# A change to a kernel

A Trainium2 kernel in raw Bass. Each change is traced through the code before it is run; then its result is given, and at the end why.

## The inputs

From the reference program:

~~~python
kernel_name = 'mk_hybrid_d1_jaxref_r8_cb97f6'
~~~

The reference program's inputs, by name, type and shape:

~~~text
L0_attn_a_x: float32 [8, 512, 128]
L0_attn_a_wq: float32 [128, 128]
L0_attn_a_bq: float32 [128]
L0_attn_a_wk: float32 [128, 128]
L0_attn_a_bk: float32 [128]
L0_attn_a_wv: float32 [128, 128]
L0_attn_a_bv: float32 [128]
L0_attn_a_wp: float32 [128, 128]
L0_attn_a_bp: float32 [128]
L0_attn_b_W_attn: float32 [128, 384]
L0_attn_b_b_attn: float32 [384]
L0_attn_b_W_proj: float32 [128, 128]
L0_attn_b_b_proj: float32 [128]
L0_ffn_Wq: float32 [128, 512]
L0_ffn_Wk: float32 [128, 512]
L0_ffn_Ws: float32 [128, 40]
L0_ffn_Wd: float32 [128, 40]
L0_ffn_Wv: float32 [5, 128, 64]
L0_ffn_Wo: float32 [5, 64, 128]
~~~

## The kernel

This version passes the check below. Parts that the changes do not touch are left out, as marked.

~~~python
import numpy as np
import concourse.bass as bass
from concourse import mybir
from contextlib import ExitStack
def attention_and_mixture(nc, x, wa, wp, ba, bv, bp, tab, wqk, wgv, wo, ident_in, mask_in, out):
    F32, F32R, BF = mybir.dt.float32, mybir.dt.float32r, mybir.dt.bfloat16
    ALU, ACT, AX = mybir.AluOpType, mybir.ActivationFunctionType, mybir.AxisListType
    B, T, C = x.shape
    P = 128
    NT = T // P
    ROUNDS = wa.shape[0]
    UNITS = ROUNDS * B
    LAST = UNITS + 3
    EPS = 1e-5
    HA, DA = 16, C // 16
    GA = 4
    SA = HA // GA
    SCALE_A = float(1.0 / np.sqrt(np.float32(DA)))
    SPLITS_Q = (0, 1, 0, 1, 2, 0)
    SPLITS_K = (0, 0, 1, 1, 0, 2)
    NSP = len(SPLITS_Q)
    ROWS_P1 = 96
    ROWS_P2 = ROWS_P1 + 2
    HF, DF, E = 8, 64, wo.shape[0] // 64
    GF = 2
    SF = HF // GF
    SCALE_F = float(DF) ** -0.5
    PAIRS = HF // 2
    NG = 2 * HF * E
    NX = E * DF
    ZCH = [(0, 128), (128, 256), (256, NX)]
# ... lines 32 to 40 left out
    NA_B = len(BANKS_A1)
    NF_B = GF * NT
    ctx = ExitStack()
    with ctx:
        def sb(name, shape, dt=F32):
            return ctx.enter_context(nc.sbuf_tensor(name, shape, dt))
        def pb(name, dt=F32):
            return ctx.enter_context(nc.psum_tensor(name, [P, 512], dt))
        class Signal:
            def __init__(self, name, per, unit=1, times=UNITS):
                self.sem = ctx.enter_context(nc.semaphore(name))
                self.per, self.unit, self.times = per, unit, times
                self.first = per * unit
            def at(self, j, n, lag=0):
                value = j * self.first + ((1 - lag) * self.per + n) * self.unit
                return min(max(value, 0), (self.times + 1) * self.first)
        ident = sb("ident", [P, P])
# ... lines 58 to 64 left out
        tab_s = sb("tab_s", [P, 2, T])
        xl = sb("xl", [P, NT, C])
        xr = sb("xr", [P, NT, C])
        xn = sb("xn", [P, NT, C])
        xnT = sb("xnT", [C, T])
# ... lines 70 to 74 left out
        parts = sb("parts", [P, 2, 3, T], BF)
        Qs = sb("Qs", [ROWS_P2, HA, T], BF)
        Ks = sb("Ks", [ROWS_P2, HA, T], BF)
        Vs = sb("Vs", [P, NT, HA, DA + 1])
        nmaxA = sb("nmaxA", [P, HA, NT])
        nmb = sb("nmb", [P, 2, GA, NT], BF)
        mrowA = sb("mrowA", [2 * GA * NT, P], BF)
        PT = sb("PT", [P, 2, NA_B, 512])
# ... lines 83 to 86 left out
        res = sb("res", [P, NT, C])
        wqk_s = sb("wqk_s", [P, 2 * HF * DF])
        wgv_s = sb("wgv_s", [P, NG + NX])
        wo_s = sb("wo_s", [P, 3, C])
        Qf = sb("Qf", [P, PAIRS, T])
        Kf = sb("Kf", [P, PAIRS, T])
        Pq = sb("Pq", [P, 2, GF * NT, T])
        gate = sb("gate", [P, E, NT, 2 * HF])
        xv = sb("xv", [P, NT, NX])
        beaten_by = sb("beaten_by", [P, E, NT, 2 * HF], BF)
        wv_s = sb("wv_s", [P, E, NT, HF])
# ... lines 98 to 106 left out
        Z = sb("Z", [P, NT, E, DF])
        ztmp = sb("ztmp", [P, 2, NT, E, DF])
        maskf = ztmp[:, 0, 0, 0:2, :].rearrange("p a b -> p (a b)")
        VBUF = 4
        vtmp = ztmp[:, :, :, :, :].rearrange("p b t e d -> p (b t e d)")[:, 0:VBUF * HF * DF].rearrange(
            "p (j h d) -> p j h d", j=VBUF, h=HF)
        ZT = parts[:, :, :, :].rearrange("p q c t -> p (q c t)").bitcast(F32).rearrange("p (c t) -> p c t", c=3)
        S1 = [pb("S1a"), pb("S1b"), pb("S1c")]
        S2 = [pb("S2a"), pb("S2b")]
        Y = pb("Y")
# ... lines 117 to 125 left out
                   "YT0", "A q",
                   "YT1", "A k",
                   "YT2",
                   "YT3", "A v", "A out",
                   "YT4", "F gate0", "F gate2", "F q0", "F q1",
                   "YT5", "F q2", "F q3"]
        N_BANKS = [NA_B] * SA + [NF_B] * SF
        NS = SA + SF
        STEPS = NA_B
        F_STEPS = [(6, 8), (6, 9), (7, 6), (7, 8)]
        V_STEPS = [(s, b) for s, bs in ((1, (8, 9)), (2, (1, 3, 5, 8)), (3, (0, 2, 4, 7)), (4, (0, 1, 3, 4, 5, 6, 7)),
                                        (5, (0, 1, 2)))
                   for b in bs]
        N1 = sum(N_BANKS)
        AHEAD = 2
        BEFORE2 = [sum(N_BANKS[:s]) for s in range(NS)]
        BEFORE1 = [sum(N_BANKS[i % NS] for i in range(AHEAD, AHEAD + s)) for s in range(NS)]
        m0_filled = Signal("m0_filled", len(M0_USES), times=LAST)
        m0_drained = Signal("m0_drained", len(M0_USES), times=LAST)
        m1_filled = Signal("m1_filled", len(M1_USES), times=LAST)
        m1_drained = Signal("m1_drained", len(M1_USES), times=LAST)
        s1_filled = Signal("s1_filled", N1, times=LAST)
        s1_read = Signal("s1_read", SA * NA_B, times=LAST)
        s2_filled = Signal("s2_filled", N1, times=LAST)
        exps_done = Signal("exps_done", N1, times=LAST)
        y_filled = Signal("y_filled", NS, times=LAST)
        y_copied = Signal("y_copied", NS, times=LAST)
        NSET = 6
        consts_loaded = Signal("consts_loaded", NSET, 16)
        x_copied = Signal("x_copied", B, 16)
        consts_cast = Signal("consts_cast", 2)
        dve_init = Signal("dve_init", 6)
        xlA_loaded = Signal("xlA_loaded", 1, 16)
        xrA_loaded = Signal("xrA_loaded", 3, 16)
        xrF_loaded = Signal("xrF_loaded", 1, 16)
        resA_stored = Signal("resA_stored", 1, 16)
        resF_stored = Signal("resF_stored", 1, 16)
        wa_loaded = Signal("wa_loaded", 4, 16)
        scattered = Signal("scattered", 2 * NSP, 16)
        rowsA_in = Signal("rowsA_in", 2 * SA, 16)
        maxF_ready = Signal("maxF_ready", SF * NF_B)
        expF_done = Signal("expF_done", SF * NF_B)
        resA_ready = Signal("resA_ready", 1)
        resF_ready = Signal("resF_ready", 1)
        varA_ready = Signal("varA_ready", 1)
        varF_ready = Signal("varF_ready", 1)
        rstdA_ready = Signal("rstdA_ready", 1)
        rstdF_ready = Signal("rstdF_ready", 1)
        xnA_ready = Signal("xnA_ready", 1)
        xnF_ready = Signal("xnF_ready", 1)
        rot_ready = Signal("rot_ready", 2)
        part0_ready = Signal("part0_ready", 2)
        rest1_ready = Signal("rest1_ready", 2)
        part1_ready = Signal("part1_ready", 2)
        part2_ready = Signal("part2_ready", 2)
        nmb_ready = Signal("nmb_ready", SA)
        masked = Signal("masked", SA * NA_B)
        sig_e = Signal("sig_e", 1)
        v_mult = Signal("v_mult", NT * E)
# ... lines 185 to 194 left out
        def bank(use):
            return M0 if use in M0_USES else M1
        def is_full(use):
            return (m0_filled if use in M0_USES else m1_filled).sem
        def is_free(use):
            return (m0_drained if use in M0_USES else m1_drained).sem
        def filled(k, use, lag=0):
            uses, signal = (M0_USES, m0_filled) if use in M0_USES else (M1_USES, m1_filled)
            return signal.sem, signal.at(k, uses.index(use) + 1, lag)
        def drained(k, use, lag=0):
            uses, signal = (M0_USES, m0_drained) if use in M0_USES else (M1_USES, m1_drained)
            return signal.sem, signal.at(k, uses.index(use) + 1, lag)
        def free_for(k, use, lag=0):
            uses, signal = (M0_USES, m0_drained) if use in M0_USES else (M1_USES, m1_drained)
            return signal.sem, signal.at(k, uses.index(use), lag)
        def s1_free(k, n):
            if n <= 0:
                return (s1_read.sem, s1_read.at(k, n, 0))
            slot = max(i for i in range(NS) if BEFORE1[i] < n)
            group, b = (slot + AHEAD) % NS, n - BEFORE1[slot]
            if group >= SA:
                return expF_done.sem, expF_done.at(k, (group - SA) * NF_B + b, 2)
            done = sum(N_BANKS[(i + AHEAD) % NS] for i in range(slot) if (i + AHEAD) % NS < SA) + b
            return s1_read.sem, s1_read.at(k, done)
        def parts_of(j):
            return dict(a=0 <= j - 1 < UNITS, f=0 <= j - 2 < UNITS, f_end=0 <= j - 3 < UNITS, a_prep=0 <= j < UNITS,
                        f_prep=0 <= j - 1 < UNITS)
        block = ctx.enter_context(nc.Block())
        @block.sync
        def _(sp):
            for s in (xlA_loaded, xrA_loaded, xrF_loaded, resA_stored, resF_stored, wa_loaded, scattered,
                      rowsA_in):
                sp.sem_inc(s.sem, s.first)
            for b in range(B):
                sp.dma_start(out[b], x[b]).then_inc(x_copied.sem, 16)
            sp.dma_start(ident[:, :], ident_in).then_inc(consts_loaded.sem, 16)
            sp.dma_start(maskf, mask_in).then_inc(consts_loaded.sem, 16)
            sp.dma_start(wqk_s[:, :], wqk).then_inc(consts_loaded.sem, 16)
            sp.dma_start(wgv_s[:, :], wgv).then_inc(consts_loaded.sem, 16)
            sp.dma_start(wo_s[:, 0:2, :], wo[0:256, :].rearrange("(c p) n -> p c n", p=P)).then_inc(consts_loaded.sem, 16)
            sp.dma_start(wo_s[0:NX - 256, 2, :], wo[256:NX, :]).then_inc(consts_loaded.sem, 16)
            sp.wait_ge(x_copied.sem, 16 * B)
            sp.wait_ge(dve_init.sem, dve_init.per)
            def stream(u):
                return out[u % B].rearrange("(t p) c -> p t c", p=P)
            def iteration(j, a, f, f_end, a_prep, f_prep):
                def rows(group):
                    sp.wait_ge(*drained(j, f"rows{group}"))
                    for i in range(2):
                        sp.dma_start(Qs[ROWS_P1 + i:ROWS_P1 + i + 1, GA * group:GA * group + GA, :],
                                     mrowA[i * GA * NT:(i + 1) * GA * NT, :]).then_inc(rowsA_in.sem, 16)
                if f_end:
                    sp.wait_ge(resA_ready.sem, resA_ready.at(j, 1, 2))
                    sp.dma_start(xr[:, :, :], stream(j - 3)).then_inc(xrF_loaded.sem, 16)
                if a:
                    rows(1)
                if a_prep:
                    sp.wait_ge(xnA_ready.sem, xnA_ready.at(j, 1, 1))
                    sp.wait_ge(resF_stored.sem, resF_stored.at(j, 1, 4))
                    sp.dma_start(xl[:, :, :], stream(j)).then_inc(xlA_loaded.sem, 16)
                    sp.wait_ge(*drained(j, "A v", 1))
                    for dst, src in ((wa_s, wa), (ba_s, ba), (bv_s, bv), (tab_s, tab)):
                        dst = dst[:, :] if len(dst.shape) == 2 else dst[:, :, :]
                        sp.dma_start(dst, src[j // B]).then_inc(wa_loaded.sem, 16)
                if a:
                    rows(2)
                if f_end:
                    sp.wait_ge(resF_ready.sem, resF_ready.at(j, 1, 3))
                    sp.dma_start(stream(j - 3), res[:, :, :]).then_inc(resF_stored.sem, 16)
                if a:
                    sp.wait_ge(resF_ready.sem, resF_ready.at(j, 1, 3))
                    sp.wait_ge(resA_ready.sem, resA_ready.at(j, 1, 2))
                    sp.dma_start(xr[:, :, :], stream(j - 1)).then_inc(xrA_loaded.sem, 16)
                    sp.dma_start(wp_s[:, :], wp[(j - 1) // B]).then_inc(xrA_loaded.sem, 16)
                    sp.dma_start(bp_s[:, :], bp[(j - 1) // B]).then_inc(xrA_loaded.sem, 16)
                    rows(3)
                if a_prep:
                    sp.wait_ge(s2_filled.sem, s2_filled.at(j, BEFORE2[SA]))
                    for qk, (dst, order) in enumerate(((Qs, SPLITS_Q), (Ks, SPLITS_K))):
                        sp.wait_ge(part2_ready.sem, part2_ready.at(j, qk + 1))
                        for r in range(NSP):
                            sp.dma_start(dst[DA * r:DA * r + DA, :, :],
                                         parts[:, qk, order[r], :]).then_inc(scattered.sem, 16)
                if a:
                    sp.wait_ge(resA_ready.sem, resA_ready.at(j, 1, 1))
                    sp.dma_start(stream(j - 1), res[:, :, :]).then_inc(resA_stored.sem, 16)
                if a_prep:
                    rows(0)
            for j in range(LAST):
                iteration(j, **parts_of(j))
            sp.wait_ge(resF_stored.sem, resF_stored.at(UNITS - 1, 1))
        @block.tensor
        def _(pe):
            for s in (m0_filled, m1_filled, s1_filled, s2_filled, y_filled):
                pe.sem_inc(s.sem, s.first)
            pe.wait_ge(consts_loaded.sem, 16 * NSET)
            pe.wait_ge(dve_init.sem, dve_init.per)
            pe.wait_ge(consts_cast.sem, consts_cast.per)
            def iteration(j, a, f, f_end, a_prep, f_prep):
                def skip(use):
                    pe.wait_ge(*free_for(j, use))
                    pe.sem_inc(is_full(use), 1)
                    pe.sem_inc(is_free(use), 1)
                def pass1(slot, b):
                    group, n = (slot + AHEAD) % NS, BEFORE1[slot] + b + 1
                    t = S1[(n - 1) % len(S1)]
                    if group >= SA and b % GF:
                        return
                    if not (a if slot < 2 else f if slot < 6 else a_prep):
                        if b == 0:
                            pe.wait_ge(*s1_free(j, n - 1))
                            pe.sem_inc(s1_filled.sem, N_BANKS[group])
                            if group < SA:
                                pe.sem_inc(s1_read.sem, N_BANKS[group])
                        return
                    if group == 0 and b == 0:
                        pe.wait_ge(scattered.sem, scattered.at(j, 2 * NSP))
                    if group == SA and b == 0:
                        pe.wait_ge(*drained(j, "F q3", 1))
                        pe.wait_ge(*drained(j, "F k3", 1))
                    pe.wait_ge(*s1_free(j, (n if group < SA else n + 1) - len(S1)))
                    if group < SA:
                        for h, qt, col in BANKS_A1[b]:
                            hh, keys = GA * group + h, (qt + 1) * P
                            nc.tensor.matmul(t[:, col:col + keys], Qs[0:ROWS_P1, hh, qt * P:keys],
                                             Ks[0:ROWS_P1, hh, 0:keys], start=True, stop=False)
                            last = nc.tensor.matmul(t[:, col + qt * P:col + keys], identb[:, :], maskb[:, :],
                                                    start=False, stop=True)
                        last.then_inc(s1_filled.sem, 1)
                    else:
                        pair, qt = group - SA, b // GF
                        for h in range(GF):
                            own = slice(DF * h, DF * h + DF)
                            nc.tensor.matmul(S1[(n - 1 + h) % len(S1)][:, :], Qf[own, pair, qt * P:qt * P + P],
                                             Kf[own, pair, :], start=True, stop=True).then_inc(s1_filled.sem, 1)
                def pass2(slot, b):
                    n = BEFORE2[slot] + b + 1
                    t = S2[(n - 1) % len(S2)]
                    if not (a if slot < SA else f):
                        if b == 0:
                            pe.wait_ge(exps_done.sem, exps_done.at(j, n - 1))
                            pe.sem_inc(s2_filled.sem, N_BANKS[slot])
                            pe.sem_inc(exps_done.sem, N_BANKS[slot])
                        return
                    if b == 0 and slot < SA:
                        pe.wait_ge(rowsA_in.sem, rowsA_in.at(j, 2 * slot + 2, 1))
                    pe.wait_ge(exps_done.sem, exps_done.at(j, n - len(S2)))
                    if slot < SA:
                        for h, kt, col in BANKS_A2[b]:
                            hh = GA * slot + h
                            last = nc.tensor.matmul(t[:, col:col + T - kt * P], Ks[0:ROWS_P2, hh, kt * P:kt * P + P],
                                                    Qs[0:ROWS_P2, hh, kt * P:T], start=True, stop=True)
                    else:
                        pe.wait_ge(expF_done.sem, expF_done.at(j, NF_B * (slot - SA) + b + 1, 2))
                        for kt in range(NT):
                            last = nc.tensor.transpose(t[:, kt * P:kt * P + P], Pq[:, slot % 2, b, kt * P:kt * P + P],
                                                       ident[:, :])
                    last.then_inc(s2_filled.sem, 1)
                def has_values(slot):
                    return f_end if slot == 0 else a if slot <= SA else f
                def values(slot, kt):
                    group = (slot - 1) % NS
                    if not has_values(slot):
                        if kt == 0:
                            pe.wait_ge(y_copied.sem, y_copied.at(j, slot))
                            pe.sem_inc(y_filled.sem, 1)
                            pe.sem_inc(y_copied.sem, 1)
                        return
                    if kt == 0:
                        pe.wait_ge(y_copied.sem, y_copied.at(j, slot))
                    if group < SA:
                        through = max(b for b in range(NA_B) if any(t <= kt for _, t, _ in BANKS_A2[b]))
                        pe.wait_ge(masked.sem, masked.at(j, NA_B * group + through + 1, 1))
                        if kt == 0:
                            if group == 0:
                                pe.wait_ge(*drained(j, "A v", 1))
                        for h in range(GA):
                            b, col = next((b, c) for b in range(NA_B) for hh, t, c in BANKS_A2[b] if (hh, t) == (h, kt))
                            last = nc.tensor.matmul(Y[32 * h:32 * h + DA + 1, kt * P:T], Vs[:, kt, GA * group + h, :],
                                                    PT[:, group % 2, b, col:col + T - kt * P],
                                                    start=(kt == 0), stop=(kt == NT - 1), tile_position=(0, 32 * h))
                    else:
                        if kt == 0:
                            pe.wait_ge(exps_done.sem, exps_done.at(j, BEFORE2[slot]))
                        if group == SA:
                            pe.wait_ge(v_acc.sem, v_acc.at(j, (E - 1) * (kt + 1), 2))
                        for h in range(GF):
                            last = nc.tensor.matmul(Y[DF * h:DF * h + DF, :], Vf[:, kt, GF * (group - SA) + h, :],
                                                    PT[:, group % 2, NT * h + kt, :],
                                                    start=(kt == 0), stop=(kt == NT - 1))
                    if kt == NT - 1:
                        last.then_inc(y_filled.sem, 1)
                def rows(group):
                    use = f"rows{group}"
                    if not (a_prep if group == 0 else a):
                        return skip(use)
                    pe.wait_ge(*free_for(j, use))
                    t = bank(use)
                    pe.wait_ge(nmb_ready.sem, nmb_ready.at(j, group + 1, 1 if group else 0))
                    nc.tensor.transpose(t[:, :].bitcast(BF)[0:2 * GA * NT, 0:P],
                                        nmb[:, :, :, :].rearrange("p j h t -> p (j h t)"),
                                        identb[:, :]).then_inc(is_full(use), 1)
# ... lines 397 to 428 left out
                def a_project_values():
                    if not a_prep:
                        return skip("A v")
                    pe.wait_ge(*free_for(j, "A v"))
                    t = bank("A v")
                    for i in range(NT):
                        last = nc.tensor.matmul(t[:, i * C:(i + 1) * C], xnT[:, i * P:(i + 1) * P], wa_s[:, 4, :],
                                                start=True, stop=True)
                    last.then_inc(is_full("A v"), 1)
# ... lines 438 to 446 left out
                def a_output():
                    if not a:
                        return skip("A out")
                    pe.wait_ge(xrA_loaded.sem, xrA_loaded.at(j, 3, 1))
                    pe.wait_ge(*drained(j, "A yNT"))
                    pe.wait_ge(*free_for(j, "A out"))
                    t = bank("A out")
                    for i in range(NT):
                        last = nc.tensor.matmul(t[:, i * C:(i + 1) * C], yT[:, i * P:(i + 1) * P], wp_s[:, :],
                                                start=True, stop=True)
                    last.then_inc(is_full("A out"), 1)
                def f_project(p):
                    for i, use in enumerate((f"F q{p}", f"F k{p}")):
                        if not f_prep:
                            skip(use)
                            continue
                        pe.wait_ge(*free_for(j, use))
                        t = bank(use)
                        w0 = i * HF * DF + p * P
                        nc.tensor.matmul(t[:, :], wqk_s[:, w0:w0 + P], xnT[:, :], start=True,
                                         stop=True).then_inc(is_full(use), 1)
                def f_gates(i):
                    use = f"F gate{i}"
                    if not f_prep:
                        return skip(use)
                    pe.wait_ge(*free_for(j, use))
                    if i == 0:
                        pe.wait_ge(*drained(j, "F xnT"))
                    t = bank(use)
                    nc.tensor.matmul(t[:, 0:NG + NX], xnT[:, i * P:(i + 1) * P], wgv_s[:, :],
                                     start=True, stop=True).then_inc(is_full(use), 1)
                def z_transposes(c):
                    use = f"ZT{c}"
                    if not f_end:
                        return skip(use)
                    if c == 0:
                        pe.wait_ge(z_acc.sem, z_acc.at(j, HF - 1, 3))
                    lo, hi = ZCH[c]
                    pe.wait_ge(*free_for(j, use))
                    t = bank(use)
                    for i in range(NT):
                        zi = Z[:, i, :, :].rearrange("p e d -> p (e d)")
                        last = nc.tensor.transpose(t[0:hi - lo, i * P:(i + 1) * P], zi[:, lo:hi], ident[:, :])
                    last.then_inc(is_full(use), 1)
                def f_output():
                    if not f_end:
                        return skip("F out")
                    pe.wait_ge(*drained(j, "ZT2"))
                    pe.wait_ge(*drained(j, "ZT1"))
                    pe.wait_ge(*free_for(j, "F out"))
                    t = bank("F out")
                    for i in range(NT):
                        for c, (lo, hi) in enumerate(ZCH):
                            last = nc.tensor.matmul(t[:, i * C:(i + 1) * C], ZT[0:hi - lo, c, i * P:(i + 1) * P],
                                                    wo_s[0:hi - lo, c, :], start=(c == 0), stop=(c == 2))
                    last.then_inc(is_full("F out"), 1)
                for slot in range(NS):
                    for b in range(STEPS):
                        if b < N_BANKS[(slot + AHEAD) % NS]:
                            pass1(slot, b)
                        if b < N_BANKS[slot]:
                            pass2(slot, b)
                        if b in (3, 7):
                            values(slot, b // 2 - 1)
                            values(slot, b // 2)
                        at = (slot, b)
                        if b == 0:
                            value_transposes(slot)
                        if at == (2, 4):
                            xn_transposes("A xnT", a_prep)
                        if at == (2, 6):
                            a_project("A q")
                        if at == (2, 7):
                            a_project("A qp")
                        if at == (3, 4):
                            a_project("A k")
                            a_project("A kp")
                        if at == (5, 3):
                            a_project_values()
                        if at == (5, 2):
                            a_y_transposes()
                        if at == (5, 4):
                            a_output()
                        if at == (6, 1):
                            xn_transposes("F xnT", f_prep)
                        if b == 3 and (slot + 1) % NS < SA:
                            rows((slot + 1) % NS)
                        if at == (6, 5):
                            f_gates(0)
                            f_gates(1)
                        if at == (6, 6):
# ... lines 538 to 550 left out
        def _(act):
            for s in (exps_done, expF_done, y_copied, part0_ready, part1_ready, sig_e):
                act.sem_inc(s.sem, s.first)
            act.wait_ge(consts_loaded.sem, 16 * NSET)
            nc.scalar.activation(identb[:, :], ident[:, :], ACT.Copy).then_inc(consts_cast.sem, 1)
            nc.scalar.activation(maskb[:, :], maskf, ACT.Copy).then_inc(consts_cast.sem, 1)
            def iteration(j, a, f, f_end, a_prep, f_prep):
                def drain(use, dst, src):
                    act.wait_ge(*filled(j, use))
                    nc.scalar.activation(dst, src, ACT.Copy).then_inc(is_free(use), 1)
# ... lines 561 to 574 left out
                def exps_f(slot, b):
# ... lines 576 to 580 left out
                    nc.scalar.activation(Pq[:, g % 2, b, :], S1[(n - 1) % len(S1)][:, :], ACT.Exp,
                                         bias=nmaxF[:, GF * g + h, qt:qt + 1],
                                         accum_out=denF[:, qt, GF * g + h:GF * g + h + 1]).then_inc(expF_done.sem, 1)
                def rows(group):
                    if not (a_prep if group == 0 else a):
                        return
                    act.wait_ge(rowsA_in.sem, rowsA_in.at(j, 2 * group, 1 if group else 0))
                    drain(f"rows{group}", mrowA[:, :], bank(f"rows{group}")[:, :].bitcast(BF)[0:2 * GA * NT, 0:P])
                def part0(qk):
                    act.wait_ge(rot_ready.sem, rot_ready.at(j, qk + 1))
                    if qk == 0:
                        act.wait_ge(scattered.sem, scattered.at(j, 0))
                    nc.scalar.activation(parts[:, qk, 0, :], rot, ACT.Copy).then_inc(part0_ready.sem, 1)
                def part1(qk):
                    act.wait_ge(rest1_ready.sem, rest1_ready.at(j, qk + 1))
                    nc.scalar.activation(parts[:, qk, 1, :], rot2, ACT.Copy).then_inc(part1_ready.sem, 1)
                def f_copies(p):
                    act.wait_ge(expF_done.sem, expF_done.at(j, NF_B * (p + 1), 2))
                    act.wait_ge(*filled(j, f"F q{p}"))
                    nc.scalar.activation(Qf[:, p, :], bank(f"F q{p}")[:, :], ACT.Copy,
                                         scale=SCALE_F).then_inc(is_free(f"F q{p}"), 1)
                    drain(f"F k{p}", Kf[:, p, :], bank(f"F k{p}")[:, :])
                def f_gates(i):
                    use = f"F gate{i}"
                    if i == 0:
                        act.wait_ge(v_mult.sem, v_mult.at(j, v_mult.per, 2))
                    act.wait_ge(*filled(j, use))
                    nc.scalar.activation(gate[:, :, i, :], bank(use)[:, 0:NG].rearrange("p (e g) -> p e g", e=E), ACT.Copy)
                    nc.scalar.activation(xv[:, i, :], bank(use)[:, NG:NG + NX], ACT.Copy).then_inc(is_free(use), 1)
                for slot in range(NS):
                    for b in range(STEPS):
# ... lines 612 to 621 left out
                        if b == 3 and (slot + 1) % NS < SA:
                            rows((slot + 1) % NS)
                        if at == (2, 5) and a_prep:
                            act.wait_ge(*filled(j, "A v", 1))
# ... lines 626 to 635 left out
                            f_copies(F_STEPS.index(at))
                        if at == (6, 5) and f_prep:
                            f_gates(0)
                            f_gates(1)
                        if at == (6, 6) and f_prep:
                            f_gates(2)
                            f_gates(3)
                        if at == (1, 9) and f_end:
                            for c in range(3):
                                lo, hi = ZCH[c]
                                if c == 0:
                                    act.wait_ge(scattered.sem, scattered.at(j, 0))
                                drain(f"ZT{c}", ZT[0:hi - lo, c, :], bank(f"ZT{c}")[0:hi - lo, :])
                        if at == (6, 7) and f_prep:
                            act.wait_ge(*drained(j, "F gate2"))
                            act.wait_ge(*drained(j, "F gate3"))
                            nc.scalar.activation(wv_s[:, :, :, :].rearrange("p e t h -> p (e t) h"),
                                                 gate[:, :, :, 0:HF].rearrange("p e t h -> p (e t) h"),
                                                 ACT.Exp, scale=-1.0).then_inc(sig_e.sem, 1)
            for j in range(LAST):
                iteration(j, **parts_of(j))
        @block.vector
        def _(dve):
            for s in (m0_drained, m1_drained, s1_read, maxF_ready, resA_ready, resF_ready, varA_ready, varF_ready, xnA_ready,
                      xnF_ready, rot_ready, nmb_ready, v_mult, z_mult, lnA_chain, lnF_chain, maxA_chain,
                      normA_chain, pick_chain, mix_chain):
                dve.sem_inc(s.sem, s.first)
            nc.vector.memset(Qs[:, :, :], 0.0).then_inc(dve_init.sem, 1)
            nc.vector.memset(Ks[:, :, :], 0.0).then_inc(dve_init.sem, 1)
            nc.vector.memset(Y[:, :], 0.0).then_inc(dve_init.sem, 1)
            nc.vector.memset(Vs[:, :, :, :], 1.0).then_inc(dve_init.sem, 1)
            nc.vector.memset(minus_half[:, :], -0.5).then_inc(dve_init.sem, 1)
            dve.wait_ge(dve_init.sem, 5)
            nc.vector.memset(Ks[ROWS_P1:ROWS_P2, :, :], 1.0).then_inc(dve_init.sem, 1)
            dve.wait_ge(dve_init.sem, dve_init.per)
            def iteration(j, a, f, f_end, a_prep, f_prep):
                def variances(src, chain, var_ready, lag):
                    for i in range(NT):
                        last = nc.vector.bn_stats(stats[:, i, :], src[:, i, :])
                    last.then_inc(chain.sem, 1)
                    dve.wait_ge(chain.sem, chain.at(j, 1, lag))
                    for i in range(NT):
                        last = nc.vector.bn_aggr(mv[:, i, :], stats[:, i, :])
                    last.then_inc(chain.sem, 1)
                    dve.wait_ge(chain.sem, chain.at(j, 2, lag))
                    nc.vector.tensor_scalar(var_eps[:, :], mv[:, :, 1], EPS, None, ALU.add).then_inc(var_ready.sem, 1)
                def normalise(src, rstd_ready, xn_ready, lag):
                    dve.wait_ge(rstd_ready.sem, rstd_ready.at(j, 1, lag))
                    for i in range(NT):
                        last = nc.vector.tensor_scalar(xn[:, i, :], src[:, i, :], mv[:, i, 0:1], rstd[:, i:i + 1],
                                                       ALU.subtract, ALU.mult)
                    last.then_inc(xn_ready.sem, 1)
                def rotate(qk, half):
                    use = (("A q", "A qp"), ("A k", "A kp"))[qk][half]
                    if qk == 0 and half == 0:
                        dve.wait_ge(wa_loaded.sem, wa_loaded.at(j, 4))
                    if qk and half == 0:
                        dve.wait_ge(part2_ready.sem, part2_ready.at(j, 1))
                    dve.wait_ge(*filled(j, use))
                    nc.vector.scalar_tensor_tensor((rot, rot2)[half], bank(use)[:, :],
                                                   ba_s[:, 2 * qk + half:2 * qk + half + 1], tab_s[:, half, :],
# ... lines 697 to 701 left out
                def a_values():
                    dve.wait_ge(y_filled.sem, y_filled.at(j, SA + 1))
                    dve.wait_ge(*filled(j, "A v"))
                    nc.vector.tensor_tensor(
                        Vs[:, :, :, 0:DA], bank("A v")[:, :].rearrange("p (t h d) -> p t h d", t=NT, h=HA),
                        bv_s[:, :].rearrange("p (h d) -> p h d", h=HA).unsqueeze(1).broadcast_to([P, NT, HA, DA]),
                        ALU.add).then_inc(is_free("A v"), 1)
                def maxima(slot, b):
                    group, n = (slot + AHEAD) % NS, BEFORE1[slot] + b + 1
                    dve.wait_ge(s1_filled.sem, s1_filled.at(j, n))
                    t = S1[(n - 1) % len(S1)]
                    if group < SA:
                        segs = BANKS_A1[b]
                        h0, qt0, _ = segs[0]
                        if len(segs) == 2 and segs[1][1] == qt0:
                            last = nc.vector.tensor_reduce(nmaxA[:, GA * group + h0:GA * group + h0 + 2, qt0],
                                                           t[:, :].rearrange("p (h k) -> p h k", h=2), AX.X, ALU.max,
                                                           negate=True)
                        else:
                            for h, qt, col in segs:
                                last = nc.vector.tensor_reduce(nmaxA[:, GA * group + h, qt:qt + 1],
                                                               t[:, col:col + (qt + 1) * P], AX.X, ALU.max, negate=True)
                        last.then_inc(s1_read.sem, 1)
                    else:
                        qt, h = divmod(b, GF)
                        nc.vector.tensor_reduce(nmaxF[:, GF * (group - SA) + h, qt:qt + 1], t[:, :], AX.X, ALU.max,
                                                negate=True).then_inc(maxF_ready.sem, 1)
                def split_maxima(group, lag):
                    slot = (group - AHEAD) % NS
                    if group == 1:
                        dve.wait_ge(s1_read.sem, s1_read.at(j, SA * NA_B, 1))
                    else:
                        dve.wait_ge(s1_read.sem, s1_read.at(j, NA_B * ((group + 2) % SA + 1)))
                    before = (group - 1) % SA
                    dve.wait_ge(*filled(j, f"rows{before}", 1 if group == 1 else 0))
                    src = nmaxA[:, GA * group:GA * group + GA, :]
                    nc.vector.tensor_copy(nmb[:, 0, :, :], src).then_inc(maxA_chain.sem, 1)
                    dve.wait_ge(maxA_chain.sem, maxA_chain.at(j, group + 1, lag))
                    nc.vector.tensor_tensor(nmb[:, 1, :, :], src, nmb[:, 0, :, :], ALU.subtract).then_inc(nmb_ready.sem, 1)
# ... lines 741 to 749 left out
                def a_output():
                    dve.wait_ge(outA_chain.sem, outA_chain.at(j, 1, 1))
                    dve.wait_ge(*filled(j, "A out"))
                    flat = res[:, :, :].rearrange("p t c -> p (t c)")
                    nc.vector.tensor_tensor(flat, bank("A out")[:, :], flat, ALU.add).then_inc(resA_ready.sem, 1)
                    dve.wait_ge(resA_ready.sem, resA_ready.at(j, 1, 1))
                    dve.sem_inc(is_free("A out"), 1)
# ... lines 757 to 770 left out
                def f_count(half):
                    dve.wait_ge(pick_chain.sem, pick_chain.at(j, 1, 1))
                    n = E * NT * HF
                    by = beaten_by[:, :, :, :].rearrange("p e t g -> p (e t g)")
                    beats = cmp_[:, :, :, :].rearrange("p b a g -> p (a g) b")
                    with nc.allow_low_precision(reason="counts of at most 4 are exact in bfloat16"):
                        nc.vector.tensor_reduce(by[:, n * half:n * half + n], beats[:, n * half:n * half + n, :],
                                                AX.X, ALU.add).then_inc(pick_chain.sem, 1)
# ... lines 779 to 804 left out
                def f_mix_weights():
                    dve.wait_ge(expF_done.sem, expF_done.at(j, expF_done.per, 2))
                    nc.vector.reciprocal(recF[:, :, :], denF[:, :, :]).then_inc(mix_chain.sem, 1)
                    dve.wait_ge(mix_chain.sem, mix_chain.at(j, 1, 2))
# ... lines 809 to 813 left out
                def f_mix(g, h, lag):
                    if h == 0:
                        if g == 0:
                            dve.wait_ge(mix_chain.sem, mix_chain.at(j, 2, lag))
                        dve.wait_ge(*filled(j, f"YT{SA + g}"))
                    y = bank(f"YT{SA + g}")[:, :].rearrange("p (t h d) -> p t h d", t=NT, h=GF)
                    hh = GF * g + h
                    if hh == 1:
                        dve.wait_ge(v_acc.sem, v_acc.at(j, v_acc.per, lag))
                    if hh > 2:
                        dve.wait_ge(z_acc.sem, z_acc.at(j, hh - 2, lag))
                    nc.vector.tensor_tensor(ztmp[:, hh % 2, :, :, :] if hh else Z[:, :, :, :],
                                            y[:, :, h:h + 1, :].broadcast_to([P, NT, E, DF]),
                                            wz[:, :, :, hh].rearrange("p e t -> p t e").unsqueeze(3).broadcast_to([P, NT, E, DF]),
                                            ALU.mult).then_inc(z_mult.sem, 1)
                    if h == GF - 1:
                        dve.wait_ge(z_mult.sem, z_mult.at(j, GF * g + GF, lag))
                        dve.sem_inc(is_free(f"YT{SA + g}"), 1)
                def f_output():
                    dve.wait_ge(xrF_loaded.sem, xrF_loaded.at(j, 1, 3))
                    dve.wait_ge(resA_stored.sem, resA_stored.at(j, 1, 2))
                    dve.wait_ge(*filled(j, "F out"))
                    nc.vector.tensor_tensor(res[:, :, :].rearrange("p t c -> p (t c)"), bank("F out")[:, :],
                                            xr[:, :, :].rearrange("p t c -> p (t c)"), ALU.add).then_inc(resF_ready.sem, 1)
                    dve.wait_ge(resF_ready.sem, resF_ready.at(j, 1, 3))
                    dve.sem_inc(is_free("F out"), 1)
                for slot in range(NS):
                    nxt = (slot + 1) % NS
                    if nxt < SA and (a if nxt else a_prep):
                        split_maxima(nxt, 1 if nxt else 0)
                    for b in range(STEPS):
                        if b < N_BANKS[(slot + AHEAD) % NS] and (a if slot < 2 else f if slot < 6 else a_prep):
                            maxima(slot, b)
                        at = (slot, b)
                        if b in (1, 3) and slot in (0, 1, 6, 7) and (f if slot > 1 else f_end):
                            if (slot, b) == (6, 1):
                                f_mix_weights()
                            f_mix((slot - 2) % NS - SA, b // 2, 3 if slot < 2 else 2)
                        if at == (1, 6) and a_prep:
                            dve.wait_ge(xlA_loaded.sem, xlA_loaded.at(j, 1))
                            variances(xl, lnA_chain, varA_ready, 0)
                        if at in ((2, 6), (2, 7), (3, 5), (3, 6)) and a_prep:
                            rotate(*divmod(((2, 6), (2, 7), (3, 5), (3, 6)).index(at), 2))
                        if at == (1, 9) and a_prep:
                            normalise(xl, rstdA_ready, xnA_ready, 0)
                        if at == (5, 9) and f_prep:
                            normalise(res, rstdF_ready, xnF_ready, 1)
                        if at == (5, 3) and a_prep:
                            a_values()
                        if at == (5, 5) and a:
                            a_output()
                        if at in ((6, 7), (6, 8)) and f_prep:
                            for e in ((0, 1), (2, 3, 4))[b - 7]:
                                f_compare(e)
                        if at in ((6, 9), (7, 0)) and f_prep:
                            f_count(slot - 6)
                        if at in ((7, 1), (7, 2), (7, 9)) and f_prep:
                            f_sigmoid((1, 2, 9).index(b))
                        if at in V_STEPS and f:
                            f_value_product(*divmod(V_STEPS.index(at), E))
                        if at == (2, 1) and f_end:
                            f_output()
                        if at == (5, 7) and f_prep:
                            variances(res, lnF_chain, varF_ready, 1)
                        if b == 0 and 2 <= slot < 2 + SA and a:
                            a_norm(slot - 2)
            for j in range(LAST):
                iteration(j, **parts_of(j))
        @block.gpsimd
        def _(pool):
            for s in (rstdA_ready, rstdF_ready, outA_chain, rest1_ready, part2_ready, masked, v_acc, z_acc):
                pool.sem_inc(s.sem, s.first)
            pool.wait_ge(dve_init.sem, dve_init.per)
            def iteration(j, a, f, f_end, a_prep, f_prep):
                def mask(slot, b):
                    pool.wait_ge(exps_done.sem, exps_done.at(j, BEFORE2[slot] + b + 1))
                    tiles = PT[:, slot % 2, b, :].rearrange("p (k c) -> p k c", c=P)
                    if len(BANKS_A2[b]) == 2:
                        v, pattern = tiles[:, 0::BANKS_A2[b][1][2] // P, :], [[0, 2], [1, P]]
                    else:
                        v, pattern = tiles[:, 0, :], [[1, P]]
                    last = nc.gpsimd.affine_select(out=v, in_=v, compare_op=ALU.is_ge, fill=0.0, base=0,
                                                   pattern=pattern, channel_multiplier=-1)
                    last.then_inc(masked.sem, 1)
                def deviations(var_ready, rstd_ready, lag):
                    pool.wait_ge(var_ready.sem, var_ready.at(j, 1, lag))
                    nc.gpsimd.tensor_tensor(rstd[:, :], var_eps[:, :], minus_half[:, :], ALU.pow).then_inc(rstd_ready.sem, 1)
                def rest1(qk):
                    pool.wait_ge(part0_ready.sem, part0_ready.at(j, qk + 1))
                    nc.gpsimd.tensor_tensor(rot2, rot, parts[:, qk, 0, :], ALU.subtract).then_inc(rest1_ready.sem, 1)
                def part2(qk):
                    pool.wait_ge(part1_ready.sem, part1_ready.at(j, qk + 1))
                    nc.gpsimd.tensor_tensor(parts[:, qk, 2, :], rot2, parts[:, qk, 1, :],
                                            ALU.subtract).then_inc(part2_ready.sem, 1)
                def f_value_sum(i, e):
                    if e == 0:
                        return
                    n = i * (E - 1) + e
                    pool.wait_ge(v_mult.sem, v_mult.at(j, i * E + e + 1, 2))
                    if n > 1:
                        pool.wait_ge(v_acc.sem, v_acc.at(j, n - 1, 2))
                    nc.gpsimd.tensor_tensor(Vf[:, i, :, :], Vf[:, i, :, :], vtmp[:, n % VBUF, :, :],
                                            ALU.add).then_inc(v_acc.sem, 1)
                def f_mix(g, h, lag):
                    hh = GF * g + h
                    if hh:
                        pool.wait_ge(z_mult.sem, z_mult.at(j, hh + 1, lag))
                        if hh > 1:
                            pool.wait_ge(z_acc.sem, z_acc.at(j, hh - 1, lag))
                        nc.gpsimd.tensor_tensor(Z[:, :, :, :], Z[:, :, :, :], ztmp[:, hh % 2, :, :, :],
                                                ALU.add).then_inc(z_acc.sem, 1)
                for slot in range(NS):
                    for b in range(STEPS):
# ... lines 927 to 935 left out
                        if at == (4, 8) and a:
                            pool.wait_ge(xrA_loaded.sem, xrA_loaded.at(j, 3, 1))
                            pool.wait_ge(resF_stored.sem, resF_stored.at(j, 1, 3))
                            nc.gpsimd.tensor_tensor(res[:, :, :], xr[:, :, :],
                                                    bp_s[:, :].unsqueeze(1).broadcast_to([P, NT, C]),
                                                    ALU.add).then_inc(outA_chain.sem, 1)
# ... lines 942 to 949 left out
def kernel(L0_attn_a_x, L0_attn_a_wq, L0_attn_a_bq, L0_attn_a_wk, L0_attn_a_bk, L0_attn_a_wv, L0_attn_a_bv, L0_attn_a_wp,
# ... lines 951 to 955 left out
    B, T, C = x.shape
    H, D = 16, C // 16
    plain = [h * D + d for d in range(D) for h in range(H)]
    swapped = [h * D + (d + D // 2) % D for d in range(D) for h in range(H)]
    def layout(wq, wk, wv, wp, bq, bk, bv, bp):
        w = np.stack([wq[:, plain], wq[:, swapped], wk[:, plain], wk[:, swapped], wv], 1)
        b = np.stack([bq[plain], bq[swapped], bk[plain], bk[swapped]], 1)
        return w, wp, b, np.broadcast_to(bv, (C, C)), np.broadcast_to(bp, (C, C))
# ... lines 964 to 978 left out
    E, _, DH = Wv.shape
    HE = L0_ffn_Ws.shape[1]
    gates = np.concatenate([np.asarray(w).reshape(C, HE // E, E) for w in (L0_ffn_Ws, L0_ffn_Wd)], 1)
    arrays = {
# ... lines 983 to 988 left out
        "tab": np.stack(tabs).astype(np.float32),
        "wqk": np.concatenate([np.asarray(L0_ffn_Wq), np.asarray(L0_ffn_Wk)], 1),
        "wgv": np.concatenate([gates.transpose(0, 2, 1).reshape(C, 2 * HE), Wv.transpose(1, 0, 2).reshape(C, E * DH)], 1),
        "wo": Wo.reshape(E * DH, C),
        "ident": np.eye(128, dtype=np.float32),
        "mask": np.triu(np.full((128, 128), -1e30, np.float32), 1),
# ... lines 995 to 997 left out
    args = [nc.dram_tensor(f"in_{n}", v.shape, mybir.dt.from_np(v.dtype), kind="ExternalInput").ap()
            for n, v in arrays.items()]
    args.append(nc.dram_tensor("out_x", (B, T, C), mybir.dt.float32, kind="ExternalOutput").ap())
# ... lines 1001 to 1004 left out
~~~

## The check

Each version is built for the chip and then run in the instruction-level simulator with its race detector on. The run must end, and the outputs must be finite and agree with the reference within bounds. A version can fail by a data race, a semaphore race, a deadlock, NaN or inf, wrong values, a read of memory that it has not written, or a refusal by the build. The simulator fills memory that was never written with NaN and refuses most reads of bytes that still belong to an earlier tile.

## Change 1, to the kernel above

~~~diff
--- before.py
+++ after.py
@@ -150,11 +150,12 @@
         exps_done = Signal("exps_done", N1, times=LAST)
         y_filled = Signal("y_filled", NS, times=LAST)
         y_copied = Signal("y_copied", NS, times=LAST)
-        NSET = 6
+        NSET = 2
         consts_loaded = Signal("consts_loaded", NSET, 16)
-        x_copied = Signal("x_copied", B, 16)
+        weights_loaded = Signal("weights_loaded", 4, 16)
+        ones_ready = Signal("ones_ready", 1)
         consts_cast = Signal("consts_cast", 2)
-        dve_init = Signal("dve_init", 6)
+        dve_init = Signal("dve_init", 3)
         xlA_loaded = Signal("xlA_loaded", 1, 16)
         xrA_loaded = Signal("xrA_loaded", 3, 16)
         xrF_loaded = Signal("xrF_loaded", 1, 16)
@@ -225,18 +226,12 @@
             for s in (xlA_loaded, xrA_loaded, xrF_loaded, resA_stored, resF_stored, wa_loaded, scattered,
                       rowsA_in):
                 sp.sem_inc(s.sem, s.first)
-            for b in range(B):
-                sp.dma_start(out[b], x[b]).then_inc(x_copied.sem, 16)
             sp.dma_start(ident[:, :], ident_in).then_inc(consts_loaded.sem, 16)
             sp.dma_start(maskf, mask_in).then_inc(consts_loaded.sem, 16)
-            sp.dma_start(wqk_s[:, :], wqk).then_inc(consts_loaded.sem, 16)
-            sp.dma_start(wgv_s[:, :], wgv).then_inc(consts_loaded.sem, 16)
-            sp.dma_start(wo_s[:, 0:2, :], wo[0:256, :].rearrange("(c p) n -> p c n", p=P)).then_inc(consts_loaded.sem, 16)
-            sp.dma_start(wo_s[0:NX - 256, 2, :], wo[256:NX, :]).then_inc(consts_loaded.sem, 16)
-            sp.wait_ge(x_copied.sem, 16 * B)
-            sp.wait_ge(dve_init.sem, dve_init.per)
             def stream(u):
                 return out[u % B].rearrange("(t p) c -> p t c", p=P)
+            def stream_in(u):
+                return (x if u < B else out)[u % B].rearrange("(t p) c -> p t c", p=P)
             def iteration(j, a, f, f_end, a_prep, f_prep):
                 def rows(group):
                     sp.wait_ge(*drained(j, f"rows{group}"))
@@ -251,11 +246,16 @@
                 if a_prep:
                     sp.wait_ge(xnA_ready.sem, xnA_ready.at(j, 1, 1))
                     sp.wait_ge(resF_stored.sem, resF_stored.at(j, 1, 4))
-                    sp.dma_start(xl[:, :, :], stream(j)).then_inc(xlA_loaded.sem, 16)
+                    sp.dma_start(xl[:, :, :], stream_in(j)).then_inc(xlA_loaded.sem, 16)
                     sp.wait_ge(*drained(j, "A v", 1))
                     for dst, src in ((wa_s, wa), (ba_s, ba), (bv_s, bv), (tab_s, tab)):
                         dst = dst[:, :] if len(dst.shape) == 2 else dst[:, :, :]
                         sp.dma_start(dst, src[j // B]).then_inc(wa_loaded.sem, 16)
+                if j == 0:
+                    sp.dma_start(wqk_s[:, :], wqk).then_inc(weights_loaded.sem, 16)
+                    sp.dma_start(wgv_s[:, :], wgv).then_inc(weights_loaded.sem, 16)
+                    sp.dma_start(wo_s[:, 0:2, :], wo[0:256, :].rearrange("(c p) n -> p c n", p=P)).then_inc(weights_loaded.sem, 16)
+                    sp.dma_start(wo_s[0:NX - 256, 2, :], wo[256:NX, :]).then_inc(weights_loaded.sem, 16)
                 if a:
                     rows(2)
                 if f_end:
@@ -264,7 +264,7 @@
                 if a:
                     sp.wait_ge(resF_ready.sem, resF_ready.at(j, 1, 3))
                     sp.wait_ge(resA_ready.sem, resA_ready.at(j, 1, 2))
-                    sp.dma_start(xr[:, :, :], stream(j - 1)).then_inc(xrA_loaded.sem, 16)
+                    sp.dma_start(xr[:, :, :], stream_in(j - 1)).then_inc(xrA_loaded.sem, 16)
                     sp.dma_start(wp_s[:, :], wp[(j - 1) // B]).then_inc(xrA_loaded.sem, 16)
                     sp.dma_start(bp_s[:, :], bp[(j - 1) // B]).then_inc(xrA_loaded.sem, 16)
                     rows(3)
@@ -336,6 +336,8 @@
                             pe.sem_inc(s2_filled.sem, N_BANKS[slot])
                             pe.sem_inc(exps_done.sem, N_BANKS[slot])
                         return
+                    if b == 0 and slot == 0:
+                        pe.wait_ge(ones_ready.sem, 1)
                     if b == 0 and slot < SA:
                         pe.wait_ge(rowsA_in.sem, rowsA_in.at(j, 2 * slot + 2, 1))
                     pe.wait_ge(exps_done.sem, exps_done.at(j, n - len(S2)))
@@ -471,6 +473,7 @@
                         return skip(use)
                     pe.wait_ge(*free_for(j, use))
                     if i == 0:
+                        pe.wait_ge(weights_loaded.sem, 16 * weights_loaded.per)
                         pe.wait_ge(*drained(j, "F xnT"))
                     t = bank(use)
                     nc.tensor.matmul(t[:, 0:NG + NX], xnT[:, i * P:(i + 1) * P], wgv_s[:, :],
@@ -506,8 +509,7 @@
                             pass1(slot, b)
                         if b < N_BANKS[slot]:
                             pass2(slot, b)
-                        if b in (3, 7):
-                            values(slot, b // 2 - 1)
+                        if b % 2 == 1 and b < 2 * NT:
                             values(slot, b // 2)
                         at = (slot, b)
                         if b == 0:
@@ -660,13 +662,10 @@
                       xnF_ready, rot_ready, nmb_ready, v_mult, z_mult, lnA_chain, lnF_chain, maxA_chain,
                       normA_chain, pick_chain, mix_chain):
                 dve.sem_inc(s.sem, s.first)
-            nc.vector.memset(Qs[:, :, :], 0.0).then_inc(dve_init.sem, 1)
-            nc.vector.memset(Ks[:, :, :], 0.0).then_inc(dve_init.sem, 1)
+            nc.vector.memset(Qs[64:96, :, :], 0.0)
             nc.vector.memset(Y[:, :], 0.0).then_inc(dve_init.sem, 1)
             nc.vector.memset(Vs[:, :, :, :], 1.0).then_inc(dve_init.sem, 1)
             nc.vector.memset(minus_half[:, :], -0.5).then_inc(dve_init.sem, 1)
-            dve.wait_ge(dve_init.sem, 5)
-            nc.vector.memset(Ks[ROWS_P1:ROWS_P2, :, :], 1.0).then_inc(dve_init.sem, 1)
             dve.wait_ge(dve_init.sem, dve_init.per)
             def iteration(j, a, f, f_end, a_prep, f_prep):
                 def variances(src, chain, var_ready, lag):
@@ -841,6 +840,8 @@
                     nxt = (slot + 1) % NS
                     if nxt < SA and (a if nxt else a_prep):
                         split_maxima(nxt, 1 if nxt else 0)
+                    if j == 0 and slot == SA:
+                        nc.vector.memset(Ks[ROWS_P1:ROWS_P2, :, :], 1.0).then_inc(ones_ready.sem, 1)
                     for b in range(STEPS):
                         if b < N_BANKS[(slot + AHEAD) % NS] and (a if slot < 2 else f if slot < 6 else a_prep):
                             maxima(slot, b)
~~~

### Trace

1. Hunks in order.
 - Signals: NSET 6 to 2, `x_copied` removed, `weights_loaded` (4, 16) and `ones_ready` (1) added, `dve_init` 6 to 3.
 - SP start: the DRAM copy x to out, the four weight loads and the waits on `x_copied` and `dve_init` go; `stream_in` is added.
 - SP iteration: `xl` and `xr` (for A) read through `stream_in`; the four weight loads move into j == 0.
 - PE: a wait on `ones_ready` in `pass2` slot 0; a wait on `weights_loaded` in `f_gates(0)`; `values` at b = 1, 3, 5, 7, one kt each.
 - DVE start: memsets of all Qs and all Ks go, `Qs[64:96]` is set to zero without an increment; the Ks ones memset moves to j == 0, slot SA.

2. Sizes. `f_gates(0)` to `f_gates(3)` and the full-bank tiles give NT = 4, T = 512. `t[:, i * C:(i + 1) * C]` for i < NT in a 512-column bank, with `xnT = sb("xnT", [C, T])` on at most 128 partitions, allows C up to 128. `xn_transposes` is partly left out, but `wqk_s` has P partitions and is loaded whole from `wqk`, whose rows number C (`gates`/`wgv` are likewise reshaped to C rows). So C = 128 and DA = 128 // 16 = 8. As a cross-check, the scatter moves `parts[:, qk, order[r], :]`, 128 × 512 elements, into `dst[DA * r:DA * r + DA, :, :]`, DA × 16 × 512; equality gives DA = 8.

3. Constants and counts. `consts_loaded` now receives two DMAs, 32, and both PE and ACT wait for 16 * 2 = 32: ident and maskf, which is all that `identb` and `maskb` need. `dve_init` gets increments from the Y, Vs and minus_half memsets, 3, matching `dve_init.per`. The Qs memset has no increment; it precedes three incremented instructions on the strict FIFO VectorE, the same form as `last.then_inc` in `variances`. No unreachable count here.

4. The moved weight loads. Are they landed before use? First use is `f_prep`, j = 1, and `f_gates(0)` waits for 64, four DMAs of 16. The M1 order puts "F gate0" before "F q0", so the projections follow on PE. `wo_s` is first read in `f_output`, j = 3. SP at j = 0 reaches the loads after waiting `drained(j, "A v", 1)` with lag, which is a starting value. Ordered by PE program order after that wait.

5. The removed x copy. `stream_in(u)` gives x for u < B and out afterwards. Unit u's first write of out is the `resA_stored` DMA; the F reload uses `stream(j - 3)`, after that unit's A store as before. The final out of every batch is written by A and F stores. The values read are those the copy would have delivered.

6. The removed SP wait on `dve_init`. Which SP DMA writes bytes that DVE initialises? The scatter writes Qs and Ks rows 0 to 47; `rows` writes Qs 96 and 97. The remaining memset covers Qs 64 to 95 and Ks 96 to 97. The row ranges are disjoint, so no write-write conflict arises.

7. The ones rows. DVE writes `Ks[ROWS_P1:ROWS_P2]` at j = 0, slot 4. `pass2` with A runs only for j >= 1 and slot 0 waits `ones_ready` >= 1 before the first read of Ks rows 96 and 97. `pass1` reads `Ks[0:ROWS_P1, ...]`, rows 0 to 95, so it does not touch them. One increment, one wait: closed.

8. The removed zeros. What does pass 1 read? `Qs[0:ROWS_P1, hh, ...]` and `Ks[0:ROWS_P1, hh, 0:keys]` with ROWS_P1 = 96: 96 contraction rows on both sides. Who writes them? Scatter, r = 0: rows 0 to 7; r = 3: rows 24 to 31; r = 5, last: rows 40 to 47. So 6 × 8 = 48 rows in each of Qs and Ks. Before the change the full memsets supplied zeros in rows 48 to 95. Now `Qs[64:96, :, :]` covers Qs 64 to 95 only. Qs rows 48 to 63 have no writer, and Ks rows 48 to 95 have no writer: the moved memset starts at 96 and `rows` goes to Qs only. The DVE, ACT, Pool and SP preludes are printed and hold no other write to Qs or Ks.

9. Could zero on one side mask the other? For rows 64 to 95 the product is 0 times an unwritten Ks value; for rows 48 to 63 both sides are unwritten. Unwritten SBUF is NaN, and 0 × NaN is NaN. The Trainium skill states that a matmul is `lhsT.T @ rhs`, summed over the partition rows, so one NaN row makes every score NaN. The first such matmul is j = 0, group 0, slot 6 ((6 + 2) % 8 = 0), b = 0, since `a_prep` holds at j = 0 and the branch `slot < 6` fails. It waits `scattered.at(0, 12)`, which the scatter reaches; nothing there supplies the missing rows.

10. Following it on: the mask matmul accumulates -1e30 onto NaN, `maxima` reduces a bank full of NaN into `nmaxA`, `split_maxima` puts it in `nmb`, and `rows` copies it to Qs rows 96 and 97. At j = 1 `pass2` reads 98 rows, again with rows 48 to 95 unwritten, so exps, PT, Y and the A output follow. NaN arises on every schedule.

11. `values` earlier. For slot 5, group SA, kt = 0 at b = 1 needs `v_acc` 4, kt = 3 at b = 7 needs 16; V_STEPS has finished 20 products by (5, 2) and the needed first five by (2, 5). Skipped slots act at kt == 0, b = 1, and increment both counters themselves. For A groups the mask schedule and Y copy steps lie in left-out lines of `iteration`, so a stall cannot be shown. At j = 0 `values` is all skips, ahead of any trouble.

12. Weighing. The counts, weight order, stream source and ones rows close. The one certain fault is the missing zero padding of Qs 48 to 63 and Ks 48 to 95, met at the first pass-1 matmul of j = 0. It is a read of never-written SBUF, which the simulator shows by the NaN it filled in; the first symptom is therefore forecast as NaN on the way to the output, with a direct refusal of the unwritten read as the less likely label.

Verdict before the run: it produces NaN or inf (chance of passing: 4 in 100).

### Result

The version read memory that it had not written, or went out of bounds.

~~~text
RuntimeError: Attempt to read data for sbuf tensor Qs (id: 25) accessed memory that's partially uninitialized
~~~

## Trying a fix

Step 8 already names this fault: the tensor `Qs` of the message is the first operand of the pass 1 matmul, and its rows 48 to 63 have lost their writer, as have `Ks` rows 48 to 95. The full memsets' removal set it off. Rows 0 to 95 of both must be cleared before the scatter.

~~~diff
--- before.py
+++ after.py
@@ -156,5 +156,5 @@
         ones_ready = Signal("ones_ready", 1)
         consts_cast = Signal("consts_cast", 2)
-        dve_init = Signal("dve_init", 3)
+        dve_init = Signal("dve_init", 5)
         xlA_loaded = Signal("xlA_loaded", 1, 16)
         xrA_loaded = Signal("xrA_loaded", 3, 16)
@@ -663,5 +663,6 @@
                       normA_chain, pick_chain, mix_chain):
                 dve.sem_inc(s.sem, s.first)
-            nc.vector.memset(Qs[64:96, :, :], 0.0)
+            nc.vector.memset(Qs[0:ROWS_P1, :, :], 0.0).then_inc(dve_init.sem, 1)
+            nc.vector.memset(Ks[0:ROWS_P1, :, :], 0.0).then_inc(dve_init.sem, 1)
             nc.vector.memset(Y[:, :], 0.0).then_inc(dve_init.sem, 1)
             nc.vector.memset(Vs[:, :, :, :], 1.0).then_inc(dve_init.sem, 1)
~~~

Both memsets cover every padding row and start at partition 0. Five increments match `dve_init.per`. The scatter stays behind them without the removed SP wait: Pool waits for `dve_init` before any `part2`, and SP waits for `part2_ready`. Rows 96 and 97 stay with `rows` and the moved ones memset, behind `ones_ready`. The remaining risk is a second fault in the earlier `values` or the direct reads of `x`, partly resting on left-out lines; a pass is more likely. Chance of passing: 88 in 100.

The patched version passed the check.

The run confirms that zeros in the padding rows let the check pass, with the rest of change 1 in place; it was not run on a chip. The patch cures the fault. It takes back one part of the change: PE and Pool again wait behind memsets of rows 0 to 95 of `Qs` and `Ks`. The message names `Qs` alone, and both tensors were cleared in one patch, so the share of `Ks` rests on the printed code. "Rows 0 to 95 of both must be cleared" asks too much: in change 1 only `Qs` rows 48 to 63 and `Ks` rows 48 to 95 lack a writer, and the scatter writes rows 0 to 47 of both. The forecast's doubt about `values` rested partly on left-out lines.

## Why change 1 failed

The rule comes from the code: pass 1 contracts `ROWS_P1 = 96` rows, so each of those rows needs a writer in both operands, and the six scatter DMAs per tensor supply only half of them. Before the change the whole-tensor memsets protected these matmuls.

A chip (not run) could be harmed too: rows 48 to 63 multiply leftover bytes by leftover bytes, and rows 64 to 95 multiply zero by leftovers that could be NaN.

The trace in hindsight. The cause was right; the predicted form was not. Step 8 decided it, and its row counts recount correctly.

Step 12 is false: "a direct refusal of the unwritten read as the less likely label". The simulator refused the read itself.

Step 10 is false: "NaN arises on every schedule". The run stopped at a read of Qs. Also false there: "again with rows 48 to 95 unwritten". For Qs only rows 48 to 63 are; rows 64 to 95 are zeroed.

Step 11 left the A groups' `values` timing open because of left-out lines. The failing run does not settle that, but the patched version keeps the same `values` schedule and passed. The trace named no second fault, and the patched version showed none.

To carry over. When a whole-tensor memset is narrowed, list the rows each matmul contracts against every remaining writer, for both operands; zeros on one side do not excuse unwritten rows on the other.
